# A change to a kernel

A Trainium2 kernel in raw Bass. Each change is traced through the code before it is run; then its result is given, and at the end why.

## The inputs

From the reference program:

~~~python
kernel_name = 'mk_vit_tower_d2_tok_img1024_r4_a0db8c'
~~~

The reference program's inputs, by name, type and shape:

~~~text
x: float32 [16, 3, 96, 96]
L0_tok_W_lin: float32 [256, 768]
L0_tok_b_lin: float32 [256]
L0_tok_class_token: float32 [1, 1, 256]
L0_tok_position_embeddings: float32 [1, 37, 256]
L0_attn_norm1_w: float32 [256]
L0_attn_norm2_w: float32 [256]
L0_attn_g_wq: float32 [256, 256]
L0_attn_g_kv_down: float32 [256, 64]
L0_attn_g_k_up: float32 [64, 64]
L0_attn_g_v_up: float32 [64, 64]
L0_attn_g_wo: float32 [256, 256]
L0_attn_l_wq: float32 [256, 256]
L0_attn_l_wk: float32 [256, 64]
L0_attn_l_wv: float32 [256, 64]
L0_attn_l_wo: float32 [256, 256]
L0_ffn_gate_w: float32 [32, 256]
L0_ffn_gate_bias: float32 [32]
L0_ffn_expert_gate: float32 [32, 128, 256]
L0_ffn_expert_up: float32 [32, 128, 256]
L0_ffn_expert_down: float32 [32, 256, 128]
L0_ffn_shared_gate: float32 [256, 256]
L0_ffn_shared_up: float32 [256, 256]
L0_ffn_shared_down: float32 [256, 256]
L1_attn_qkv_w: float32 [768, 256]
L1_attn_qkv_b: float32 [768]
L1_attn_out_w: float32 [256, 256]
L1_attn_out_b: float32 [256]
L1_ffn_w1: float32 [1024, 256]
L1_ffn_b1: float32 [1024]
L1_ffn_w2: float32 [256, 1024]
L1_ffn_b2: float32 [256]
~~~

## The kernel

This version passes the check below. Parts that the changes do not touch are left out, as marked.

~~~python
from contextlib import ExitStack
import concourse.bass as bass
from concourse import mybir
B = 16
PATCH, GRID = 16, 6
S = GRID * GRID + 1
T = B * S
D = 256
P = 128
C = D // P
KT = 3 * PATCH * PATCH // P
HEADS, KVH, HD = 16, 4, 16
LAT = 64
HALF = T // 2
HB = B // 2
PAIRS = B // 2
EP = 64
ROWS = 64 + S
TP = 640
HALFPOS = HEADS // 2
G4 = HEADS // KVH
VP = 2 * HD
EC = HEADS * S
EXPERTS, TOPK, GROUPS, PER_GROUP = 32, 8, 4, 8
SHARED = 2
UNITS = EXPERTS + SHARED
INNER = 128
EW = 3 * D
TT = 5
FF = 1024
FC = FF // P
DVE_CHUNKS, ACT_CHUNKS, POOL_CHUNKS = (4, 5), 4, (6, 7)
ROUTED_SCALING = 2.5
LN_EPS, RMS_EPS = 1e-5, 1e-6
START_BUSY = 16
BUSY = ((7, (0, 4, 14)), (0, (5, 0, 10)), (3, (5, 0, 8)), (7, (6, 4, 14)), (3, (5, 4, 10)))
LEAD = 3
QK_UNITS = ((0, 0), (1, 0), (2, 0), (2, 1), (0, 1), (1, 1))
ACT_VARIANTS = 2
WPIECES, VPIECES = 8, 8
WPIECE, VPIECE = C * FF // WPIECES, PAIRS * HEADS * 2 * (HD + 1) // VPIECES
VZ = 1 + VPIECES + 2
QP, MIN_RANGE = 127.0, 1e-6
ROUND = 1.5 * 2.0 ** 23
CONST_COLS, VEC_COLS = {}, {}
def _columns(table, widths):
    at = 0
    for name, width in widths:
        table[name] = (at, at + width)
        at += width
    return at
NCONST = _columns(CONST_COLS, [
# ... lines 53 to 55 left out
NVEC = _columns(VEC_COLS, [
    ("pos", C * S), ("base", C * S), ("norm1", C), ("norm2", C), ("qkv_b", 6), ("out_b", C),
    ("b1", FC), ("b2", C), ("gate_bias", EXPERTS)])
NBF = P + S
def program(nc, x, w_lin, consts, consts_bf, vecs, g_wq, g_down, g_k, g_v, g_wo, l_wq, l_wk, l_wv, l_wo,
            gate_w, experts, qkv_w, out_w, w1, w2, weights, out):
    f32, f32r, bf16 = mybir.dt.float32, mybir.dt.float32r, mybir.dt.bfloat16
    ALU, ACT, AX = mybir.AluOpType, mybir.ActivationFunctionType, mybir.AxisListType
    with ExitStack() as ctx:
        def sb(name, shape, dt=f32):
            return ctx.enter_context(nc.sbuf_tensor(name, shape, dt))
        def sem(name):
            return ctx.enter_context(nc.semaphore(name))
# ... lines 69 to 82 left out
        OT = G4 * PAIRS * S
# ... lines 84 to 87 left out
        w1_sb = sb("w1_sb", [P, C * FF])
        w2_sb = sb("w2_sb", [P, FC * D])
# ... lines 90 to 93 left out
        xc = sb("xc", [P, C, T])
        sq = sb("sq", [P, C, T])
        x0 = sb("x0", [P, C, T])
        xn = sb("xn", [P, C, TP])
        ars = sb("ars", [P, T])
        ars0 = sb("ars0", [P, T])
        var = sb("var", [P, T])
        nt = sb("nt", [P, T])
# ... lines 102 to 104 left out
        PAIRCOLS = C * 4 * 2 * S
# ... lines 106 to 120 left out
        on = sb("on", [P, 2, 2, P])
# ... lines 122 to 142 left out
        NRING = 4
# ... lines 144 to 156 left out
        pk = sb("pk", [P, 4])
# ... lines 158 to 163 left out
        eps = sb("eps", [P, 4])
        spare = sb("spare", [P, 16])
        rc = sb("rc", [P, G4 * S])
        psum = ctx.enter_context(nc.psum_tensor("psum", [P, 8, 512], f32))
        ps = [psum[:, i, :] for i in range(8)]
        def const(name, rows=P):
            a, b = CONST_COLS[name]
            return cst[0:rows, a:b]
        def vector(name):
            a, b = VEC_COLS[name]
            return vec[:, a:b]
        ident_bf = cstb[:, 0:P]
        causal_bf = cstb[:, P:P + S]
        def half(hf):
            return slice(hf * HALF, (hf + 1) * HALF)
        def image(b):
            return slice(b * S, (b + 1) * S)
# ... lines 181 to 183 left out
        s_wo_w = sem("output_weights_loaded")
        s_ffw = sem("ffn_weights_loaded")
        s_moe_w = sem("router_and_last_attention_weights_loaded")
        s_ring = [sem(f"expert_loaded{i}") for i in range(NRING)]
        s_init = sem("buffers_initialised")
        s_vz = sem("zeros_and_ones_beside_the_values_ready")
        s_zero = sem("zeros_for_warming_up")
        s_tok = sem("embedding_summed")
        s_h = sem("stream_ready")
        s_mean = sem("mean_summed")
        s_cent = sem("tokens_centred")
        s_sq = sem("squares_ready")
        s_var = sem("variance_summed")
        s_ars = sem("table_rsqrt_ready")
        s_xw = sem("tokens_weighted")
        s_xn = sem("normalised_ready")
        s_x0 = sem("attention_stream_ready")
        s_lat = sem("latent_summed")
        s_latv = sem("latent_copied")
        s_proj = sem("qk_projected")
        s_qcp = sem("qk_copied")
        s_swap = sem("qk_rows_exchanged")
        s_rope = sem("rope_products_ready")
        s_rsum = sem("rope_summed")
        s_rscaled = sem("rope_scaled")
        s_qsq = sem("qk_squares_ready")
        s_qms = sem("qk_mean_square_summed")
        s_qars = sem("qk_table_rsqrt_ready")
        s_qars2 = sem("qk_table_rsqrt_squared")
# ... lines 213 to 253 left out
        s_pk = sem("peaks_ready")
# ... lines 255 to 274 left out
        s_pool_own = sem("pool_step")
        block = ctx.enter_context(nc.Block())
        NPROJ = 3 * 2
        def cent_count(n, hf):
            return 2 * {0: 0, 2: 1, 3: 2, 4: 3}[n] + hf + 1
        def score_bank(a, p):
            return 4 + 2 * (p % 2) if a < 2 else 6
        def head_at(hd):
            return hd // 4 % 2 * HALFPOS + hd // 8 * 4 + hd % 4
        def variants(engine, dst, src, p, c):
            shape = [P, 4, 2 * S]
            return engine.tensor_tensor(dst[:, p % 2, c, :, :],
                                        src[:, c, 2 * p * S:2 * (p + 1) * S].unsqueeze(1).broadcast_to(shape),
                                        const("onehot4").unsqueeze(2).broadcast_to(shape), ALU.mult)
        def store_weights(engine, q):
            engine.dma_start(weights.rearrange("e (t q k) -> e t q k", t=TT, q=4)[:, :, q, :], wtr[32 * q:32 * q + 32, :, :])\
                .then_inc(s_wout, 16)
        @block.sync
        def _(sp):
# ... lines 294 to 298 left out
            sp.dma_start(lv_sb[:], l_wv).then_inc(s_attn_w[1], 16)
            sp.dma_start(w1_sb[:], w1).then_inc(s_ffw, 16)
            sp.dma_start(w2_sb[:], w2).then_inc(s_ffw, 16)
            sp.wait_ge(s_tok, 2)
            sp.dma_start(wo_sb, g_wo).then_inc(s_wo_w, 16)
# ... lines 304 to 311 left out
            def load_expert(u, expert):
                i = u % NRING
                sp.wait_ge(s_wsh, u + 1 - NRING)
                sp.wait_ge(s_wsl, u + 1 - NRING)
                sp.dma_start(ring[i], expert).then_inc(s_ring[i], 16)
            def spread_weights(i, row):
                sp.dma_start(wb[:, i, :], row.broadcast_to([P, T])).then_inc(s_wb[i], 16)
            for u in range(NRING, 2 * NRING):
                load_expert(u, experts[u, :, :])
# ... lines 321 to 341 left out
            for hf in range(2):
                sp.wait_ge(s_fin, 2 * hf + 1)
                sp.dma_start(out[:, 0, half(hf)], x0[:, 0, half(hf)]).then_inc(s_out, 16)
            sp.wait_ge(s_out, 64)
        @block.gpsimd
        def _(pool):
            nc.gpsimd.memset(eps[:, 0:1], LN_EPS).then_inc(s_init, 1)
            nc.gpsimd.memset(eps[:, 1:2], RMS_EPS * LN_EPS / (1.0 + RMS_EPS)).then_inc(s_init, 1)
            nc.gpsimd.memset(eps[:, 2:3], RMS_EPS).then_inc(s_init, 1)
            nc.gpsimd.memset(xn[:, :, T:TP], 0.0).then_inc(s_init, 1)
            nc.gpsimd.memset(latent[:, T:TP], 0.0).then_inc(s_init, 1)
            nc.gpsimd.memset(qt[:, :, T:TP], 0.0).then_inc(s_init, 1)
            nc.gpsimd.memset(e[:, :, EC:], 1.0).then_inc(s_init, 1)
            def norm_weighted(n, weight):
                src = x0 if n == 1 else xc
                for hf in range(2):
                    if n == 1:
                        pool.wait_ge(s_x0, 2 + hf + 1)
                    else:
                        pool.wait_ge(s_cent, cent_count(n, hf))
                    for c in range(C):
                        ins = nc.gpsimd.tensor_scalar(xn[:, c, half(hf)], src[:, c, half(hf)],
                                                      weight[:, c:c + 1], 0.0, ALU.mult, ALU.add)
                    ins.then_inc(s_xw, 1)
            def rope_sums(a):
                for u in range(NPROJ):
                    n = a * NPROJ + u
                    pool.wait_ge(s_rope, n + 1)
                    if n >= 2:
                        pool.wait_ge(s_qk, n - 1)
                    nc.gpsimd.tensor_tensor(rt[:, u % 2, :], ra[:, u % 2, :], rb[:, u % 2, :], ALU.add)\
                        .then_inc(s_rsum, 1)
                    pool.wait_ge(s_rsum, n + 1)
                    pool.wait_ge(s_qars, n + 1)
                    nc.gpsimd.tensor_tensor(rt[:, u % 2, :], rt[:, u % 2, :], rs[:, u % 2, :], ALU.mult)\
                        .then_inc(s_rscaled, 1)
            pool.wait_ge(s_tok, 2)
            nc.gpsimd.memset(region[:, OT:OT + V4], 0.0).then_inc(s_vz, 1)
            norm_weighted(0, vector("norm1"))
            rope_sums(0)
            norm_weighted(1, vector("norm2"))
            rope_sums(1)
            def low_part(u, i):
                pool.wait_ge(s_wsh, u + 1)
                nc.gpsimd.tensor_tensor(wl[i], ring[i], wh[i].bitcast(f32), ALU.subtract)\
                    .then_inc(s_wsl, 1)
            def activation_low_part(n, j):
                pool.wait_ge(s_ah, n + 1)
                nc.gpsimd.tensor_tensor(al[:, j, :], act[:, j, :], ah[:, j, :].bitcast(f32), ALU.subtract)\
                    .then_inc(s_alp, 1)
            for i in range(NRING):
                low_part(i, i)
            for n in range(2 * SHARED):
                activation_low_part(n, n % 2)
            def quantise_piece(k):
                w, wq_ = ((w1_sb, w1q), (w2_sb, w2q))[k // WPIECES]
                cols = slice(k % WPIECES * WPIECE, (k % WPIECES + 1) * WPIECE)
                nc.gpsimd.tensor_scalar(w[:, cols], w[:, cols], inv[:, k // WPIECES:k // WPIECES + 1], ROUND,
                                        ALU.mult, ALU.add).then_inc(s_wqt, 1)
                pool.wait_ge(s_wqt, k + 1)
                nc.gpsimd.tensor_scalar(wq_[:].rearrange("p c n -> p (c n)")[:, cols], w[:, cols], 1.0, -ROUND,
                                        ALU.mult, ALU.add).then_inc(s_wq, 1)
            def clear_piece(k):
                cols = slice(k * VPIECE, (k + 1) * VPIECE)
                nc.gpsimd.memset(region[:, cols], 0.0).then_inc(s_vz, 1)
            for u in range(NRING, UNITS):
                low_part(u, u % NRING)
                k = u - NRING
                if k == 0:
                    pool.wait_ge(s_sc, 1)
                    pool.wait_ge(s_wo, 4)
                if k < 2 * WPIECES:
                    quantise_piece(k)
                elif k < 2 * WPIECES + VPIECES:
                    clear_piece(k - 2 * WPIECES)
                elif k == 2 * WPIECES + VPIECES:
                    pool.wait_ge(s_vz, 1 + VPIECES)
                    pool.wait_ge(s_wsl, u + 1)
                    for b in range(2):
                        nc.gpsimd.memset(v16[64 * b:64 * b + S, :, :, b, HD:HD + 1], 1.0).then_inc(s_vz, 1)
                    pool.wait_ge(s_vz, VZ)
            pool.wait_ge(s_qkev, 4)
            for p in range(PAIRS):
                if p >= 2:
                    pool.wait_ge(s_s, 2 * PAIRS + p - 1)
                for c in range(C):
                    ins = variants(nc.gpsimd, qvar, qt, p, c)
                    if c == C - 1:
                        ins.then_inc(s_qvar, 1)
            pool.wait_ge(s_sc, 5)
            for i, ch in enumerate(POOL_CHUNKS):
                nc.gpsimd.tensor_scalar(hid[:, ch, :], hid[:, ch, :], inv[:, 3:4], ROUND, ALU.mult, ALU.add)\
                    .then_inc(s_hqs, 1)
                pool.wait_ge(s_hqs, i + 1)
                nc.gpsimd.tensor_scalar(hidq[:, ch, :], hid[:, ch, :], 1.0, -ROUND, ALU.mult, ALU.add)\
                    .then_inc(s_hqp, 1)
        @block.scalar
        def _(act_e):
            own = [0]
            def link(ins):
                own[0] += 1
                ins.then_inc(s_act_own, 1)
                act_e.wait_ge(s_act_own, own[0])
            for k in range(LEAD):
                act_e.dma_start(w_lin_sb[:, k, :], w_lin[:, k, :]).then_inc(s_x[k], 16)
            act_e.dma_start(cst[:], consts).then_inc(s_cst, 16)
            act_e.dma_start(vec[:], vecs).then_inc(s_cst, 16)
            act_e.dma_start(nt[:, 0:NBF], consts_bf).then_inc(s_cst, 16)
            for k in range(LEAD, KT):
                act_e.dma_start(w_lin_sb[:, k, :], w_lin[:, k, :]).then_inc(s_x[k], 16)
# ... lines 452 to 456 left out
            warmed = [0]
            def load_table(func):
                k = warmed[0]
                warmed[0] += 1
                nc.scalar.activation(spare[:, k:k + 1], eps[:, 0:1], func)
            def norm(n, mean=True, eps_at=0):
                load_table(ACT.Abs_reciprocal_sqrt)
                for hf in range(2):
                    if mean:
                        act_e.wait_ge(s_cent, cent_count(n, hf))
                        src = xc
                    else:
                        act_e.wait_ge(s_x0, 2 + hf + 1)
                        src = x0
                    nc.scalar.activation(sq[:, :, half(hf)], src[:, :, half(hf)], ACT.Square).then_inc(s_sq, 1)
                for hf in range(2):
                    act_e.wait_ge(s_var, 2 * n + hf + 1)
                    nc.scalar.activation(ars[:, half(hf)], ps[2 + hf][:, 0:HALF], ACT.Abs_reciprocal_sqrt,
                                         bias=eps[:, eps_at:eps_at + 1]).then_inc(s_ars, 1)
            def layer_norm_scale(hf):
                act_e.wait_ge(s_xn, hf + 1)
                nc.scalar.activation(var[:, half(hf)], ps[2 + hf][:, 0:HALF], ACT.Copy)
                nc.scalar.activation(ars0[:, half(hf)], ps[2 + hf][:, 0:HALF], ACT.Abs_reciprocal_sqrt,
                                     bias=eps[:, 0:1]).then_inc(s_ars, 1)
            def latent_copied(hf):
                act_e.wait_ge(s_lat, hf + 1)
                nc.scalar.activation(latent[:, half(hf)], ps[2 + hf][0:LAT, 0:HALF], ACT.Copy).then_inc(s_latv, 1)
            def key_variants(a, hf):
                act_e.wait_ge(s_qk, a * NPROJ + QK_UNITS.index((2, hf)) + 1)
                if a == 1:
                    act_e.wait_ge(s_s, PAIRS)
                for g in range(ACT_VARIANTS):
                    ins = nc.scalar.activation(km[:, 0, g, half(hf)], sq[:, 0, half(hf)], ACT.Copy,
                                               scale=const("onehot4")[:, g:g + 1])
                ins.then_inc(s_km, 1)
            def qk_units(a):
                for u in range(NPROJ + 1):
                    n = a * NPROJ + u
                    if a == 0 and u < 2:
                        layer_norm_scale(u)
                    if a == 0 and 1 <= u < 3:
                        latent_copied(u - 1)
                    if u < NPROJ:
                        act_e.wait_ge(s_proj, n + 1)
                        if n >= 2:
                            act_e.wait_ge(s_swap, n - 1)
                        nc.scalar.activation(qcopy[:, u % 2, :], ps[4 + 2 * (u % 2)][:, 0:HALF], ACT.Copy)\
                            .then_inc(s_qcp, 1)
                        nc.scalar.activation(sq2[:, u % 2, :], ps[4 + 2 * (u % 2)][:, 0:HALF], ACT.Square)\
                            .then_inc(s_qsq, 1)
                    if u >= 1:
                        m = n - 1
                        act_e.wait_ge(s_qms, m + 1)
                        if m >= 2:
                            act_e.wait_ge(s_qk, m - 1)
                        nc.scalar.activation(rs[:, (u - 1) % 2, :], ps[(u - 1) % 2][:, 0:HALF],
                                             ACT.Abs_reciprocal_sqrt, bias=eps[:, 2:3]).then_inc(s_qars, 1)
                        act_e.wait_ge(s_qars, m + 1)
                        nc.scalar.activation(rs2[:, (u - 1) % 2, :], rs[:, (u - 1) % 2, :], ACT.Square)\
                            .then_inc(s_qars2, 1)
                    if u >= 2 and QK_UNITS[u - 2][0] == 2:
                        key_variants(a, QK_UNITS[u - 2][1])
            def outputs_copied(g):
                act_e.wait_ge(s_ott, 2 * g + 2)
                src = ps[2 + g % 2][:].rearrange("p (i w) -> p i w", i=4)
                for c in range(C):
                    dst = ot[:, c, 4 * g * S:4 * (g + 1) * S].rearrange("p (i s) -> p i s", i=4)
                    ins = nc.scalar.activation(dst, src[:, :, 64 * c:64 * c + S], ACT.Identity,
                                               bias=vector("qkv_b")[:, 4 + c:5 + c])
                ins.then_inc(s_ot, 1)
            def last_key_variants(p):
                if p >= 2:
                    act_e.wait_ge(s_sq_s, p - 1)
                for g in range(4):
                    ins = nc.scalar.activation(kvar[:, p % 2, 1, g, :], kt[:, 1, 2 * p * S:2 * (p + 1) * S], ACT.Copy,
                                               scale=const("onehot4")[:, g:g + 1])
                ins.then_inc(s_kvar1, 1)
# ... lines 534 to 551 left out
            for a in range(2):
# ... lines 553 to 564 left out
                attention(a)
            def high_part(u, i, r, reused=True):
                act_e.wait_ge(s_ring[i], r * 16 + 16)
                if reused:
                    act_e.wait_ge(s_down, 2 * (u - NRING + 1))
                    act_e.wait_ge(s_wsl, u - NRING + 1)
                nc.scalar.activation(wh[i], ring[i], ACT.Copy).then_inc(s_wsh, 1)
            AHEAD = 2
            for i in range(NRING):
# ... lines 574 to 576 left out
            for hf in range(2):
                act_e.wait_ge(s_xn, 4 + hf + 1)
                nc.scalar.activation(xh[:, :, half(hf)], xn[:, :, half(hf)], ACT.Copy).then_inc(s_xh, 1)
            act_e.wait_ge(s_log, 1)
            nc.scalar.activation(sig[:].rearrange("p t n -> p (t n)"), ps[6][:, 0:TT * EXPERTS], ACT.Sigmoid)\
                .then_inc(s_sig, 1)
            load_table(ACT.Silu)
            def expert_unit(n, j, gate, bank=4):
                act_e.wait_ge(s_g, n + 1)
                nc.scalar.activation(gate, ps[bank][:, 0:HALF], ACT.Silu).then_inc(s_sg, 1)
                act_e.wait_ge(s_act, n + 1)
                nc.scalar.activation(ah[:, j, :], act[:, j, :], ACT.Copy).then_inc(s_ah, 1)
            for i in range(SHARED):
                for j in range(2):
# ... lines 591 to 615 left out
            for hf in range(2):
                for c in range(C):
                    act_e.wait_ge(s_qkps, 4 * hf + c + 1)
                    nc.scalar.activation(qt[:, c, half(hf)], ps[4 + 2 * c + hf][:, 0:HALF], ACT.Identity,
                                         bias=vector("qkv_b")[:, c:c + 1]).then_inc(s_qkev, 1)
            for b in range(4):
                if b == 0:
# ... lines 623 to 637 left out
            for ch in range(FC):
                act_e.wait_ge(s_f1, ch + 1)
                bank = 4 + 2 * (ch % 2)
                nc.scalar.activation(hid[:, ch, :].rearrange("p (h t) -> p h t", h=2), psum[:, bank:bank + 2, 0:HALF],
                                     ACT.Gelu, bias=b1s[:, ch:ch + 1], scale=sxw[:, 0:1]).then_inc(s_hid, 1)
            act_e.wait_ge(s_sc, 5)
            for ch in range(ACT_CHUNKS):
                nc.scalar.activation(hid[:, ch, :], hid[:, ch, :], ACT.Copy, bias=ROUND, scale=inv[:, 3:4])\
                    .then_inc(s_hs, 1)
            for hf in range(2):
                act_e.wait_ge(s_fin, 2 * hf + 2)
                act_e.dma_start(out[:, 1, half(hf)], x0[:, 1, half(hf)]).then_inc(s_out, 16)
        @block.vector
        def _(dve):
            own = [0]
            def link(ins):
                own[0] += 1
                ins.then_inc(s_dve, 1)
                dve.wait_ge(s_dve, own[0])
            def bc(ap, dims):
                return ap.broadcast_to(dims)
            def newton(y, v, t, eps_at, factor=1.0):
                link(nc.vector.scalar_tensor_tensor(t, v, eps[:, eps_at:eps_at + 1], y, ALU.add, ALU.mult))
                link(nc.vector.scalar_tensor_tensor(t, t, -0.5 * factor, y, ALU.mult, ALU.mult))
                link(nc.vector.scalar_tensor_tensor(y, t, 1.5 * factor, y, ALU.add, ALU.mult))
            def centre(n):
                for hf in range(2):
                    dve.wait_ge(s_mean, cent_count(n, hf))
                    nc.vector.tensor_tensor(xc[:, :, half(hf)], h[:, :, half(hf)],
                                            bc(ps[hf][:, 0:HALF].unsqueeze(1), [P, C, HALF]), ALU.subtract)\
                        .then_inc(s_cent, 1)
            def norm_apply(n, count, eps_at=0, factor=1.0):
                for hf in range(2):
                    dve.wait_ge(s_ars, count + hf + 1)
                    t, y = nt[:, half(hf)], ars[:, half(hf)]
                    link(nc.vector.scalar_tensor_tensor(t, ps[2 + hf][:, 0:HALF], eps[:, eps_at:eps_at + 1], y,
                                                        ALU.add, ALU.mult))
                    link(nc.vector.scalar_tensor_tensor(t, t, -0.5 * factor, y, ALU.mult, ALU.mult))
                    link(nc.vector.scalar_tensor_tensor(t, t, 1.5 * factor, y, ALU.add, ALU.mult))
                    if n < 2:
                        dve.wait_ge(s_xw, 2 * n + hf + 1)
                    nc.vector.tensor_tensor(xn[:, :, half(hf)], (xn if n < 2 else xc)[:, :, half(hf)],
                                            bc(t.unsqueeze(1), [P, C, HALF]), ALU.mult).then_inc(s_xn, 1)
            def layer_norm_stream(hf):
                dve.wait_ge(s_ars, 2 + hf + 1)
                newton(ars0[:, half(hf)], var[:, half(hf)], nt[:, half(hf)], 0)
                for c in range(C):
                    ins = nc.vector.tensor_tensor(x0[:, c, half(hf)], xc[:, c, half(hf)], ars0[:, half(hf)],
                                                  ALU.mult)
                ins.then_inc(s_x0, 1)
            def reduce_peaks(k, n, bank, count):
                dve.wait_ge(s_pkt, count)
                nc.vector.tensor_reduce(pk1[0:1, k:k + n], ps[bank][0:1, 0:n * P].rearrange("p (n c) -> p n c", n=n),
                                        AX.X, ALU.max).then_inc(s_pk1, 1)
            def scales_of(k, n, bank, count):
                dve.wait_ge(s_pkb, count)
                link(nc.vector.tensor_scalar(scale[:, k:k + n], ps[bank][:, 0:n], MIN_RANGE, 1.0 / QP,
                                             ALU.max, ALU.mult))
                return nc.vector.reciprocal(inv[:, k:k + n], scale[:, k:k + n])
            def qk_units(a):
                names = (("cos_g", "sin_g"), ("cos_l", "sin_l"))[a]
                cos, sin = (bc(const(x).unsqueeze(1), [P, HB, S]) for x in names)
                def images(ap):
                    return ap.rearrange("p (b s) -> p b s", s=S)
                for u in range(NPROJ + 1):
                    n = a * NPROJ + u
                    if u < NPROJ:
                        dve.wait_ge(s_swap, n + 1)
                        b0 = 4 + 2 * (u % 2)
                        if n >= 2:
                            dve.wait_ge(s_rsum, n - 1)
                        nc.vector.tensor_tensor(images(rb[:, u % 2, :]), images(ps[b0 + 1][:, 0:HALF]), sin,
                                                ALU.mult)
                        dve.wait_ge(s_qsq, n + 1)
                        nc.vector.tensor_tensor(images(ra[:, u % 2, :]), images(ps[b0][:, 0:HALF]), cos,
                                                ALU.mult).then_inc(s_rope, 1)
                    if u >= 1:
                        w, k = u - 1, (u - 1) % 2
                        dve.wait_ge(s_qars2, n)
                        t = ps[k][:, 0:HALF]
                        link(nc.vector.scalar_tensor_tensor(t, t, eps[:, 2:3], rs2[:, k, :], ALU.add, ALU.mult))
                        dve.wait_ge(s_rscaled, n)
                        j, hf = QK_UNITS[w]
                        dst = qt[:, j, half(hf)] if j < 2 else sq[:, 0, half(hf)]
                        ins = nc.vector.scalar_tensor_tensor(dst, t, -3.0, rt[:, k, :], ALU.add, ALU.mult)
                        ins.then_inc(s_qk, 1)
                    if u >= 2 and QK_UNITS[u - 2][0] == 2:
                        hf = QK_UNITS[u - 2][1]
                        for g in range(ACT_VARIANTS, 4):
                            ins = nc.vector.tensor_scalar(km[:, 0, g, half(hf)], sq[:, 0, half(hf)],
                                                          const("onehot4")[:, g:g + 1], None, ALU.mult)
                        ins.then_inc(s_kmv, 1)
            def normalise_grouped(a, p):
                n = a * PAIRS + p
                dve.wait_ge(s_o, n + 1)
                bank = ps[p % 2]
                if n >= 1:
                    dve.wait_ge(s_on, n)
                link(nc.vector.reciprocal(rc[:], bank[:, G4 * S:2 * G4 * S]))
                nc.vector.tensor_tensor(ot4[:, :, p * S:(p + 1) * S],
                                        bank[:, 0:G4 * S].rearrange("p (g s) -> p g s", g=G4),
                                        rc[:].rearrange("p (g s) -> p g s", g=G4), ALU.mult).then_inc(s_on, 1)
            def normalise_outputs(p):
# ... lines 741 to 749 left out
                nc.vector.tensor_tensor(on[:, p % 2, :, :].rearrange("p b (h d) -> p h b d", h=HALFPOS),
                                        o[:, :, :, 0:HD],
                                        bc(den.unsqueeze(3), [P, HALFPOS, 2, HD]), ALU.mult).then_inc(s_on, 1)
            nc.vector.memset(zeros[:], 0.0).then_inc(s_zero, 1)
            dve.wait_ge(s_cst, 48)
            nc.vector.tensor_copy(cstb[:], nt[:, 0:NBF]).then_inc(s_init, 1)
            link(nc.vector.tensor_tensor(posb[:].rearrange("p c s -> p (c s)"), vector("pos"), vector("base"),
                                         ALU.add))
            for hf in range(2):
                dve.wait_ge(s_tok, hf + 1)
                for c in range(C):
                    ins = nc.vector.tensor_tensor(
                        h[:, c, half(hf)].rearrange("p (b s) -> p b s", s=S),
                        ps[2 * c + hf][:, 0:HALF].rearrange("p (b s) -> p b s", s=S),
                        bc(posb[:, c, :].unsqueeze(1), [P, HB, S]), ALU.add)
                ins.then_inc(s_h, 1)
            centre(0)
            norm_apply(0, 0, 1, (1.0 + RMS_EPS) ** -0.5)
            for a in range(2):
                if a == 1:
                    norm_apply(1, 4, 2)
                qk_units(a)
                for p in range(PAIRS):
                    normalise_grouped(a, p)
                    if a == 0 and p in (1, 3):
                        layer_norm_stream(p // 2)
                    if a == 1 and p == 1:
                        dve.wait_ge(s_ffw, 32)
                    if a == 1 and p in (1, 4):
                        nc.vector.tensor_reduce(pk[:, p // 4:p // 4 + 1], (w1_sb, w2_sb)[p // 4][:], AX.X, ALU.max,
                                                apply_absolute_value=True).then_inc(s_pk, 1)
                for hf in range(2):
                    dve.wait_ge(s_wo, 2 * a + hf + 1)
                    for m in range(C):
                        dst, src = (z[:, m, half(hf)].rearrange("p (q b s) -> p q b s", b=2, s=S)
                                    for z in ((x0, tmp)[a], x0))
                        ins = nc.vector.tensor_tensor(
                            dst, src, ps[4 + 2 * m + hf][:, 0:HALF].rearrange("p (b q s) -> p q b s", b=2, s=S),
                            ALU.add)
                    if a == 0:
                        ins.then_inc(s_x0, 1)
                    else:
                        link(ins)
                        nc.vector.tensor_tensor(h[:, :, half(hf)], h[:, :, half(hf)], tmp[:, :, half(hf)], ALU.add)\
                            .then_inc(s_h, 1)
            centre(2)
            reduce_peaks(0, 2, 6, 1)
            norm_apply(2, 6)
            for hf in range(2):
                dve.wait_ge(s_xh, hf + 1)
                nc.vector.tensor_tensor(xl[:, :, half(hf)], xn[:, :, half(hf)], xh[:, :, half(hf)].bitcast(f32),
                                        ALU.subtract).then_inc(s_xs, 1)
            scales_of(0, 2, 7, 1).then_inc(s_sc, 1)
            def shared_product(n, j):
                dve.wait_ge(s_sg, n + 1)
                dve.wait_ge(s_u, n + 1)
                nc.vector.tensor_tensor(act[:, j, :], sg[:, j, :], ps[5 + 2 * j][:, 0:HALF], ALU.mult).then_inc(s_act, 1)
            dve.wait_ge(s_sig, 1)
            bias = bc(vector("gate_bias").unsqueeze(1), [P, TT, EXPERTS])
            link(nc.vector.tensor_tensor(choice[:], sig[:], bias, ALU.add))
            for t in range(TT):
                for g in range(GROUPS):
                    ins = nc.vector.max(top[:, t, g, :], choice[:, t, g * PER_GROUP:(g + 1) * PER_GROUP])
            link(ins)
            link(nc.vector.tensor_tensor(gsum[:], top[:, :, :, 0], top[:, :, :, 1], ALU.add))
            mine = bc(gsum[:].unsqueeze(3), [P, TT, GROUPS, GROUPS])
            others = bc(gsum[:].unsqueeze(2), [P, TT, GROUPS, GROUPS])
            nc.vector.tensor_tensor(gcmp[:], others, mine, ALU.is_gt)
            link(nc.vector.tensor_tensor(geq[:], others, mine, ALU.is_equal))
# ... lines 819 to 850 left out
            def expert_unit(n, j, gate, weight):
                dve.wait_ge(s_sg, n + 1)
                nc.vector.tensor_tensor(gu[:, j, :], gate, weight, ALU.mult).then_inc(s_mulc, 1)
                dve.wait_ge(s_u, n + 1)
                dve.wait_ge(s_mulc, n + (1 - 2 * SHARED))
                nc.vector.tensor_tensor(act[:, j, :], gu[:, j, :], ps[5][:, 0:HALF], ALU.mult).then_inc(s_act, 1)
                dve.wait_ge(s_ah, n + 1)
                nc.vector.tensor_tensor(al[:, j, :], act[:, j, :], ah[:, j, :].bitcast(f32), ALU.subtract)\
                    .then_inc(s_al, 1)
# ... lines 860 to 910 left out
            nc.vector.tensor_reduce(pk[:, 2:3], xn[:, :, 0:T], AX.XY, ALU.max, apply_absolute_value=True)\
                .then_inc(s_pk, 1)
            reduce_peaks(2, 1, 7, 2)
            scales_of(2, 1, 7, 2).then_inc(s_sc, 1)
# ... lines 915 to 924 left out
            link(ins)
            nc.vector.tensor_reduce(pk[:, 3:4], peak[:], AX.X, ALU.max).then_inc(s_pk, 1)
            reduce_peaks(3, 1, 3, 3)
            scales_of(3, 1, 3, 3).then_inc(s_sc, 1)
# ... lines 929 to 949 left out
        def _(pe):
            def mm(out_, lhsT, rhs, start, stop):
                return nc.tensor.matmul(out_, lhsT, rhs, start=start, stop=stop, skip_group_check=True)
            def keep_busy(bank, count, lhsT=ident_bf, rhs=cstb[:, 0:1].broadcast_to([P, HALF])):
                for _ in range(count):
                    mm(ps[bank][:, 0:HALF], lhsT, rhs, True, True)
            def norm(n, mean=True):
                spare_bank, busy = BUSY[n]
                if n:
# ... lines 959 to 975 left out
            def latent_sums(hf):
                pe.wait_ge(s_xn, hf + 1)
                pe.wait_ge(s_ars, 2 + hf + 1)
                for c in range(C):
                    ins = mm(ps[2 + hf][0:LAT, 0:HALF], down_sb[:, c, :], xn[:, c, half(hf)], c == 0, c == C - 1)
                ins.then_inc(s_lat, 1)
            def qk_units(a):
                for u in range(NPROJ + 1):
                    n = a * NPROJ + u
                    if u < NPROJ:
                        j, hf = QK_UNITS[u]
                        if a == 0 and 1 <= u < 3:
                            latent_sums(u - 1)
                        pe.wait_ge(s_xn, 2 * a + hf + 1)
                        if a == 0 and j == 2:
                            pe.wait_ge(s_latv, hf + 1)
                        if u >= 2:
                            pe.wait_ge(s_rope, n - 1)
                        bank = ps[4 + 2 * (u % 2)][:, 0:HALF]
                        if j == 2 and a == 0:
                            ins = mm(bank, gk_sb[:], latent[:, half(hf)], True, True)
                        else:
                            for c in range(C):
                                w = wq_sb[a][:, c, j * P:(j + 1) * P] if j < 2 else lk_sb[:, c, :]
                                ins = mm(bank, w, xn[:, c, half(hf)], c == 0, c == C - 1)
                        ins.then_inc(s_proj, 1)
                    if u >= 1:
                        pe.wait_ge(s_qsq, n)
                        if u >= 3:
                            pe.wait_ge(s_qk, n - 2)
                        mm(ps[(u - 1) % 2][:, 0:HALF], const("headmean"), sq2[:, (u - 1) % 2, :], True, True)\
                            .then_inc(s_qms, 1)
                    if u < NPROJ:
                        pe.wait_ge(s_qcp, n + 1)
                        mm(ps[4 + 2 * (u % 2) + 1][:, 0:HALF], const("swap"), qcopy[:, u % 2, :], True, True)\
                            .then_inc(s_swap, 1)
# ... lines 1012 to 1025 left out
            def scores(a, p):
                n = a * PAIRS + p
                b0 = score_bank(a, p)
                if a < 2:
                    if p >= 2:
                        pe.wait_ge(s_e, n - 1)
                    for gp in range(2):
                        rows = slice(64 * gp, 64 * gp + 64)
                        for b in range(2):
                            mm(ps[b0 + gp][64 * b:64 * b + 64, 0:HALFPOS * S].rearrange("p (h s) -> p h s", s=S),
                               ident_bf[rows, rows], causal_bf[rows, :].unsqueeze(1).broadcast_to([64, HALFPOS, S]),
                               True, False)
                else:
                    pe.wait_ge(s_dg, p + 1)
                    pe.wait_ge(s_qvar, p + 1)
                    if p >= 1:
                        pe.wait_ge(s_e, n)
                    for gp in range(2):
                        mm(ps[b0 + gp][0:ROWS, 0:HALFPOS * S], pairs_r[:, 0:ROWS],
                           dg[:, p % 2, gp * HALFPOS:(gp + 1) * HALFPOS, :].rearrange("p h s -> p (h s)"),
                           True, False)
                if a == 2:
                    for c in range(C):
                        cols = slice(c * 4 * S, (c + 1) * 4 * S)
                        for r in range(2):
                            rows = slice(64 * r, 64 * r + 64)
                            for b in range(2):
                                ins = mm(ps[b0 + r][64 * b:64 * b + S, cols].rearrange("p (g s) -> p g s", g=4),
                                         kt[rows, c, image(2 * p + b)],
                                         qvar[rows, p % 2, c, :, b * S:(b + 1) * S], False, True)
                    ins.then_inc(s_s, 1)
                    return
                for k in range(0, HALFPOS, 2):
                    for gp in range(2):
                        for b in range(2):
                            cols, rows = image(2 * p + b), slice(64 * gp, 64 * gp + 64)
                            out_ = ps[b0 + gp][64 * b:64 * b + S, :]
                            ins = mm(out_[:, k * S:(k + 2) * S].rearrange("p (c s) -> p c s", c=C),
                                     km[rows, 0, k // 2, cols], qt[rows, :, cols], False, True)
                ins.then_inc(s_s, 1)
# ... lines 1066 to 1079 left out
            def weighted_values(p):
                pe.wait_ge(s_e, 2 * PAIRS + p + 1)
                if p >= 2:
                    pe.wait_ge(s_on, 2 * PAIRS + p - 1)
                for hd in range(HEADS):
                    at = head_at(hd) * S
                    rows = slice(64 * (hd % 2), 64 * (hd % 2) + EP)
                    cols = slice(hd // 2 * 2 * (HD + 1), (hd // 2 + 1) * 2 * (HD + 1))
                    ins = mm(ps[p % 2][rows, cols], e[0:ROWS, p % 2, at:at + EP],
                             v16[0:ROWS, p, hd, :, :].rearrange("p b d -> p (b d)"), True, True)
                ins.then_inc(s_o, 1)
            def transposes(p):
                pe.wait_ge(s_on, 2 * PAIRS + p + 1)
                g = p // 2
                if p % 2 == 0 and g >= 2:
                    pe.wait_ge(s_ot, g - 1)
                for b in range(2):
                    at = ((p % 2) * 2 + b) * P
                    ins = nc.tensor.transpose(ps[2 + g % 2][:, at:at + P], on[:, p % 2, b, :], const("ident"))
                ins.then_inc(s_ott, 1)
            def project_grouped(a):
                N = HALF // 2
                for hf in range(2):
                    pe.wait_ge(s_on, a * PAIRS + PAIRS // 2 * (hf + 1))
                    for m in range(C):
                        for b in range(2):
                            for g in range(G4):
                                ins = mm(ps[4 + 2 * m + hf][:, b * N:(b + 1) * N], wo_sb[:, b, g, m * P:(m + 1) * P],
                                         ot4[:, g, hf * N:(hf + 1) * N], g == 0, g == G4 - 1)
                    ins.then_inc(s_wo, 1)
            def project_out():
                for hf in range(2):
                    pe.wait_ge(s_ot, 2 * (hf + 1))
                    for m in range(C):
                        for c in range(C):
                            ins = mm(ps[4 + 2 * m + hf][:, 0:HALF], outw_sb[:, c, m * P:(m + 1) * P],
                                     ot[:, c, half(hf)], c == 0, c == C - 1)
                    ins.then_inc(s_wo, 1)
            def half_ready(a, hf):
                pe.wait_ge(s_qk, a * NPROJ + (NPROJ // 2, NPROJ)[hf])
                pe.wait_ge(s_km, 2 * a + hf + 1)
                pe.wait_ge(s_kmv, 2 * a + hf + 1)
            def attention(a):
                lead = 1 if a == 2 else 0
                for p in range(PAIRS + 2 + lead):
                    if a == 2 and p < PAIRS:
                        row_scores(p)
                    if a == 2 and p == lead:
                        pe.wait_ge(s_v, 6)
                    if a < 2 and p == PAIRS // 2:
                        half_ready(a, 1)
                    if 0 <= p - lead < PAIRS:
                        scores(a, p - lead)
                    if 0 <= p - lead - 1 < PAIRS:
                        if a < 2 and p == 1:
                            pe.wait_ge(s_v, a + 1)
                            pe.wait_ge(s_qk, NPROJ * (a + 1))
                        if a < 2:
                            grouped_values(a, p - 1)
                        else:
                            weighted_values(p - 2)
                    if a == 2 and 0 <= p - lead - 2:
                        transposes(p - 3)
            def peak_rows(k, n, bank, count):
                pe.wait_ge(s_pk, count)
                for q in range(n):
                    ins = mm(ps[bank][0:1, q * P:(q + 1) * P], pk[:, k + q:k + q + 1], const("ident"), True, True)
                ins.then_inc(s_pkt, 1)
            def peak_broadcast(k, n, bank, count):
                pe.wait_ge(s_pk1, count)
                mm(ps[bank][:, 0:n], const("ones", 1), pk1[0:1, k:k + n], True, True).then_inc(s_pkb, 1)
            pe.wait_ge(s_zero, 1)
            keep_busy(7, START_BUSY, zeros[:, 0:P], zeros[:, 0:HALF])
            for k in range(KT):
                pe.wait_ge(s_x[k], 32)
# ... lines 1155 to 1186 left out
            def seed(m):
                for hf in range(2):
                    mm(ps[2 * m + hf][:, 0:HALF], const("ident"), h[:, m, half(hf)], True, False)
# ... lines 1190 to 1200 left out
            def three(out_, parts_w, parts_x, start, stop):
                (w_hi, w_lo), (x_hi, x_lo) = parts_w, parts_x
                mm(out_, w_hi, x_hi, start, False)
                mm(out_, w_hi, x_lo, False, False)
                return mm(out_, w_lo, x_hi, False, stop)
# ... lines 1206 to 1271 left out
            pe.wait_ge(s_down, 2 * UNITS)
            mm(ps[7][0:1, 0:1], const("ones")[:, 0:1], const("ones")[:, 0:1], True, True).then_inc(s_acc, 1)
            norm(3)
            for hf in range(2):
# ... lines 1276 to 1334 left out
    def put(name, a):
        lo, hi = CONST_COLS[name]
        c[:, lo:hi] = a
# ... lines 1338 to 1362 left out
    def chunks(w):
        k, n = w.shape
        return np.ascontiguousarray(w.reshape(k // P, P, n).transpose(1, 0, 2))
# ... lines 1366 to 1370 left out
    def put(name, rows):
        lo, hi = VEC_COLS[name]
        v[:, lo:hi] = rows.reshape(P, hi - lo)
# ... lines 1374 to 1389 left out
    def by_group(w):
        rows = w.reshape(KVH, C, 2, HD, D).transpose(0, 3, 2, 1, 4).reshape(KVH, HD, G4, D)
        padded = np.zeros((KVH, 2, HD, 2, G4, D), w.dtype)
        for b in range(2):
            padded[:, b, :, b] = rows
        return padded.reshape(P, 2, G4, D)
# ... lines 1396 to 1416 left out
_ORDER = ["x", "w_lin", "consts", "consts_bf", "vecs", "g_wq", "g_down", "g_k", "g_v", "g_wo", "l_wq", "l_wk",
          "l_wv", "l_wo", "gate_w", "experts", "qkv_w", "out_w", "w1", "w2"]
def kernel(**inputs):
# ... lines 1420 to 1425 left out
    args = [nc.dram_tensor(f"in_{k}", arrays[k].shape, mybir.dt.from_np(arrays[k].dtype), kind="ExternalInput").ap()
            for k in _ORDER]
    out = nc.dram_tensor("out", (P, C, T), mybir.dt.float32, kind="ExternalOutput").ap()
    weights = nc.dram_tensor("weights", (EXPERTS, TT * P), mybir.dt.float32, kind="Internal").ap()
# ... lines 1430 to 1434 left out
~~~

## The check

Each version is built for the chip and then run in the instruction-level simulator with its race detector on. The run must end, and the outputs must be finite and agree with the reference within bounds. A version can fail by a data race, a semaphore race, a deadlock, NaN or inf, wrong values, a read of memory that it has not written, or a refusal by the build. The simulator fills memory that was never written with NaN and refuses most reads of bytes that still belong to an earlier tile.

## Change 1, to the kernel above

~~~diff
--- before.py
+++ after.py
@@ -35,6 +35,7 @@
 START_BUSY = 16
 BUSY = ((7, (0, 4, 14)), (0, (5, 0, 10)), (3, (5, 0, 8)), (7, (6, 4, 14)), (3, (5, 4, 10)))
 LEAD = 3
+ATTENTION_BUSY = 12
 QK_UNITS = ((0, 0), (1, 0), (2, 0), (2, 1), (0, 1), (1, 1))
 ACT_VARIANTS = 2
 WPIECES, VPIECES = 8, 8
@@ -197,6 +198,7 @@
         s_ars = sem("table_rsqrt_ready")
         s_xw = sem("tokens_weighted")
         s_xn = sem("normalised_ready")
+        s_x0s = sem("attention_stream_normalised")
         s_x0 = sem("attention_stream_ready")
         s_lat = sem("latent_summed")
         s_latv = sem("latent_copied")
@@ -356,7 +358,7 @@
                 src = x0 if n == 1 else xc
                 for hf in range(2):
                     if n == 1:
-                        pool.wait_ge(s_x0, 2 + hf + 1)
+                        pool.wait_ge(s_x0, hf + 1)
                     else:
                         pool.wait_ge(s_cent, cent_count(n, hf))
                     for c in range(C):
@@ -375,10 +377,26 @@
                     pool.wait_ge(s_qars, n + 1)
                     nc.gpsimd.tensor_tensor(rt[:, u % 2, :], rt[:, u % 2, :], rs[:, u % 2, :], ALU.mult)\
                         .then_inc(s_rscaled, 1)
+            own = [0]
+            def link(ins):
+                own[0] += 1
+                ins.then_inc(s_pool_own, 1)
+                pool.wait_ge(s_pool_own, own[0])
+            def layer_norm_stream(hf):
+                pool.wait_ge(s_ars, 2 + hf + 1)
+                y, v, t = ars0[:, half(hf)], var[:, half(hf)], nt[:, half(hf)]
+                link(nc.gpsimd.tensor_tensor(t, v, y, ALU.mult))
+                link(nc.gpsimd.tensor_tensor(t, t, y, ALU.mult))
+                link(nc.gpsimd.tensor_scalar(t, t, -0.5, 1.5, ALU.mult, ALU.add))
+                link(nc.gpsimd.tensor_tensor(t, t, y, ALU.mult))
+                nc.gpsimd.tensor_tensor(x0[:, :, half(hf)], xc[:, :, half(hf)],
+                                        t.unsqueeze(1).broadcast_to([P, C, HALF]), ALU.mult).then_inc(s_x0s, 1)
             pool.wait_ge(s_tok, 2)
             nc.gpsimd.memset(region[:, OT:OT + V4], 0.0).then_inc(s_vz, 1)
             norm_weighted(0, vector("norm1"))
             rope_sums(0)
+            for hf in range(2):
+                layer_norm_stream(hf)
             norm_weighted(1, vector("norm2"))
             rope_sums(1)
             def low_part(u, i):
@@ -466,7 +484,7 @@
                         act_e.wait_ge(s_cent, cent_count(n, hf))
                         src = xc
                     else:
-                        act_e.wait_ge(s_x0, 2 + hf + 1)
+                        act_e.wait_ge(s_x0, hf + 1)
                         src = x0
                     nc.scalar.activation(sq[:, :, half(hf)], src[:, :, half(hf)], ACT.Square).then_inc(s_sq, 1)
                 for hf in range(2):
@@ -475,7 +493,7 @@
                                          bias=eps[:, eps_at:eps_at + 1]).then_inc(s_ars, 1)
             def layer_norm_scale(hf):
                 act_e.wait_ge(s_xn, hf + 1)
-                nc.scalar.activation(var[:, half(hf)], ps[2 + hf][:, 0:HALF], ACT.Copy)
+                nc.scalar.activation(var[:, half(hf)], ps[2 + hf][:, 0:HALF], ACT.Identity, bias=eps[:, 0:1])
                 nc.scalar.activation(ars0[:, half(hf)], ps[2 + hf][:, 0:HALF], ACT.Abs_reciprocal_sqrt,
                                      bias=eps[:, 0:1]).then_inc(s_ars, 1)
             def latent_copied(hf):
@@ -656,10 +674,6 @@
                 dve.wait_ge(s_dve, own[0])
             def bc(ap, dims):
                 return ap.broadcast_to(dims)
-            def newton(y, v, t, eps_at, factor=1.0):
-                link(nc.vector.scalar_tensor_tensor(t, v, eps[:, eps_at:eps_at + 1], y, ALU.add, ALU.mult))
-                link(nc.vector.scalar_tensor_tensor(t, t, -0.5 * factor, y, ALU.mult, ALU.mult))
-                link(nc.vector.scalar_tensor_tensor(y, t, 1.5 * factor, y, ALU.add, ALU.mult))
             def centre(n):
                 for hf in range(2):
                     dve.wait_ge(s_mean, cent_count(n, hf))
@@ -678,13 +692,8 @@
                         dve.wait_ge(s_xw, 2 * n + hf + 1)
                     nc.vector.tensor_tensor(xn[:, :, half(hf)], (xn if n < 2 else xc)[:, :, half(hf)],
                                             bc(t.unsqueeze(1), [P, C, HALF]), ALU.mult).then_inc(s_xn, 1)
-            def layer_norm_stream(hf):
-                dve.wait_ge(s_ars, 2 + hf + 1)
-                newton(ars0[:, half(hf)], var[:, half(hf)], nt[:, half(hf)], 0)
-                for c in range(C):
-                    ins = nc.vector.tensor_tensor(x0[:, c, half(hf)], xc[:, c, half(hf)], ars0[:, half(hf)],
-                                                  ALU.mult)
-                ins.then_inc(s_x0, 1)
+            def weight_peak(k, w):
+                nc.vector.tensor_reduce(pk[:, k:k + 1], w[:], AX.X, ALU.max, apply_absolute_value=True).then_inc(s_pk, 1)
             def reduce_peaks(k, n, bank, count):
                 dve.wait_ge(s_pkt, count)
                 nc.vector.tensor_reduce(pk1[0:1, k:k + n], ps[bank][0:1, 0:n * P].rearrange("p (n c) -> p n c", n=n),
@@ -771,15 +780,13 @@
                 qk_units(a)
                 for p in range(PAIRS):
                     normalise_grouped(a, p)
-                    if a == 0 and p in (1, 3):
-                        layer_norm_stream(p // 2)
-                    if a == 1 and p == 1:
-                        dve.wait_ge(s_ffw, 32)
-                    if a == 1 and p in (1, 4):
-                        nc.vector.tensor_reduce(pk[:, p // 4:p // 4 + 1], (w1_sb, w2_sb)[p // 4][:], AX.X, ALU.max,
-                                                apply_absolute_value=True).then_inc(s_pk, 1)
+                if a == 0:
+                    dve.wait_ge(s_ffw, 32)
+                    weight_peak(0, w1_sb)
                 for hf in range(2):
                     dve.wait_ge(s_wo, 2 * a + hf + 1)
+                    if a == 0:
+                        dve.wait_ge(s_x0s, hf + 1)
                     for m in range(C):
                         dst, src = (z[:, m, half(hf)].rearrange("p (q b s) -> p q b s", b=2, s=S)
                                     for z in ((x0, tmp)[a], x0))
@@ -792,6 +799,8 @@
                         link(ins)
                         nc.vector.tensor_tensor(h[:, :, half(hf)], h[:, :, half(hf)], tmp[:, :, half(hf)], ALU.add)\
                             .then_inc(s_h, 1)
+                if a == 0:
+                    weight_peak(1, w2_sb)
             centre(2)
             reduce_peaks(0, 2, 6, 1)
             norm_apply(2, 6)
@@ -1132,6 +1141,8 @@
                         scores(a, p - lead)
                     if 0 <= p - lead - 1 < PAIRS:
                         if a < 2 and p == 1:
+                            if a == 0:
+                                keep_busy(3, ATTENTION_BUSY)
                             pe.wait_ge(s_v, a + 1)
                             pe.wait_ge(s_qk, NPROJ * (a + 1))
                         if a < 2:
~~~

### Trace

1. The diff, in order.
   - Constant `ATTENTION_BUSY = 12`; new semaphore `s_x0s`.
   - Pool `norm_weighted(1)` and ACT `norm(mean=False)` lower the `s_x0` wait from `2 + hf + 1` to `hf + 1`.
   - Pool gains `link` on `s_pool_own` and `layer_norm_stream`, which touches `ars0`, `var`, `nt`, `xc`, `x0`. It runs between `rope_sums(0)` and `norm_weighted(1)`.
   - ACT writes `var` with `Identity` and bias `eps[:, 0:1]` in place of `Copy`.
   - DVE loses `newton` and `layer_norm_stream`, and gains `weight_peak`.
   - The `w1_sb` and `w2_sb` peaks move to attention 0, with the `s_ffw` 32 wait. The residual add waits on `s_x0s`.
   - PE gets `keep_busy(3, ATTENTION_BUSY)` in attention 0 at `p == 1`, on PSUM bank 3.

2. Are the `s_x0` counts right? Formerly `layer_norm_stream` added 1 and 2, and the residual adds 3 and 4. Now only `if a == 0: ins.then_inc(s_x0, 1)` increments: hf=0 gives 1, hf=1 gives 2. Both printed waiters ask `hf + 1`, so they still mean that the residual half is finished. The PE lines of `norm` are left out, and whether they wait on `s_x0` cannot be read. The two printed waiters were lowered together.

3. Are the Pool inputs ready? `pool.wait_ge(s_ars, 2 + hf + 1)` asks 3, then 4. `norm(0)` yields 1 and 2, and `layer_norm_scale(0)` and `(1)` yield 3 and 4 on the `ars0` write. `norm(1)` is behind these on ACT, so nothing else can supply 3 or 4. `var` is written by the preceding ACT instruction, which carries no increment. The Trainium skill's PSUM page calls the ScalarE queue strict FIFO, and the increment comes from the later ACT write. So `var` precedes `ars0`, which is the edge DVE relied on formerly. `xc` comes from `centre(0)`, and Pool has already waited `s_cent` for both halves in `norm_weighted(0)`.

4. Does `nt` collide? DVE `norm_apply(0)` uses `nt[:, half(hf)]` and ends with an `s_xn` increment on the multiply that reads `t`. ACT `layer_norm_scale(hf)` waits `s_xn` at `hf + 1` before raising `s_ars` to 3 + hf. Pool therefore starts after DVE is finished with that half. The next DVE writer is `norm_apply(1, 4, 2)`, which waits `s_ars` 5. ACT gives 5 only after both squares, which need `s_x0` 1 and 2, which DVE gives after `s_x0s` 1 and 2. Pool's last read of `t` carries `s_x0s`. Both directions are ordered. The initial `consts_bf` DMA into `nt[:, 0:NBF]` was copied out by DVE long before.

5. Does Pool order its own chain? Each of the first four instructions goes through `link`: `s_pool_own` reaches 1, 2, 3, 4 for hf=0 and 5 to 8 for hf=1, with a wait after each. The final multiply follows the fourth wait. `s_pool_own` has no other use in the wholly printed Pool block. Operands are all SBUF: `var`, `ars0`, `nt`, `xc`, `x0`. GpSimd has no PSUM port, and the bank had been copied to `var`. The shapes are [128, 296], and [128, 2, 296] with `t` broadcast over dim 1; `variants` passes the same kind of broadcast on Pool.

6. Is the arithmetic the same? `var` now holds v+eps through Identity with bias. The steps are t=(v+eps)y, then t·y, then 1.5−0.5(v+eps)y², then times y. That is the old Newton result with eps counted once. The old `ars0` update in place has no other printed reader; x0 is `xc * t`.

7. Does DVE read `x0` too early? `dve.wait_ge(s_x0s, hf + 1)` sits before the adds. The Pool increment covers both chunks of that half in one instruction. The `(q b s)` regrouping stays inside `half(hf)`, which holds 8 images. The add writes `x0` in place, and Pool's next read, in `norm_weighted(1)`, waits `s_x0`.

8. Can this deadlock? Pool reaches `layer_norm_stream` after `rope_sums(0)`, which depends on DVE and ACT `qk_units(0)` only. Those precede DVE's `s_x0s` wait. DVE's `s_ffw` 32 wait needs the two SP DMAs, which are issued before SP waits `s_tok`. No cycle appears. Removing DVE's `s_ars` 3/4 waits leaves its attention work dependent on its own `s_o` and `s_on`.

9. Do the moved peaks hold? `w1_sb` and `w2_sb` are loaded by the two `s_ffw` DMAs, and 32 means both landed. `s_pk` still goes 1, 2 for columns 0 and 1 before `reduce_peaks(0, 2, 6, 1)`. Quantising overwrites `w1_sb` only after `s_sc` 1, which follows that reduction. Closed.

10. Is bank 3 free at `keep_busy(3, 12)`? Its earlier readers:
    - DVE `norm_apply(0)` half 1, before `s_xn` 2, on which PE waits.
    - ACT `layer_norm_scale(1)`, before `s_ars` 4, on which PE waits in `latent_sums(1)`.
    - ACT `latent_copied(1)`, before `s_latv` 2, on which PE waits at u=3, unit (2, 1).

    Scores at p=0 use banks 4 and 5, at p=1 banks 6 and 7; grouped outputs use `ps[p % 2]`, banks 0 and 1. The operands `ident_bf` and `cstb` are long initialised.

11. Could the values of attention 0 sit in bank 3? The busy matmuls come before `pe.wait_ge(s_v, a + 1)`, so a reader of the value bank may still be active then. Eight pairs of 64 columns would fill 512 columns, one bank, and one `s_v` increment per grouped attention fits a single bank. Which bank is left out. Bank 2 would be harmless; bank 3 would be a race on whatever reads it. No printed line shows bank 3 in use there.

12. Weighing. The stream normalisation, its counts, its scratch `nt` and the two peaks are ordered by printed lines. The riskiest new access is the PE write of bank 3, whose printed readers close through `s_latv` 2; the value bank stays unseen. If it were bank 3, a data race would come first. The printed lines show no fault, so the forecast is a pass with that reserve.

Verdict before the run: it passes the check (chance of passing: 77 in 100).

### Result

The version passed the check. It also gave the right result on a Trainium2 chip.

## Why change 1 passed

A near version failed with a semaphore race:

~~~text
SemaphoreRace: DVE (I-1172) waits for semaphore $128 attention_stream_ready >= 2, which can be met by Pool (I-266) (incremented it to 2) and also by DVE (I-1169) (incremented it to 3): on hardware the wait may pass after either.
~~~

From that version to this one:

~~~diff
--- before.py
+++ after.py
@@ -199,4 +199,5 @@
         s_xw = sem("tokens_weighted")
         s_xn = sem("normalised_ready")
+        s_x0s = sem("attention_stream_normalised")
         s_x0 = sem("attention_stream_ready")
         s_lat = sem("latent_summed")
@@ -358,5 +359,5 @@
                 for hf in range(2):
                     if n == 1:
-                        pool.wait_ge(s_x0, 2 + hf + 1)
+                        pool.wait_ge(s_x0, hf + 1)
                     else:
                         pool.wait_ge(s_cent, cent_count(n, hf))
@@ -390,5 +391,5 @@
                 link(nc.gpsimd.tensor_tensor(t, t, y, ALU.mult))
                 nc.gpsimd.tensor_tensor(x0[:, :, half(hf)], xc[:, :, half(hf)],
-                                        t.unsqueeze(1).broadcast_to([P, C, HALF]), ALU.mult).then_inc(s_x0, 1)
+                                        t.unsqueeze(1).broadcast_to([P, C, HALF]), ALU.mult).then_inc(s_x0s, 1)
             pool.wait_ge(s_tok, 2)
             nc.gpsimd.memset(region[:, OT:OT + V4], 0.0).then_inc(s_vz, 1)
@@ -484,5 +485,5 @@
                         src = xc
                     else:
-                        act_e.wait_ge(s_x0, 2 + hf + 1)
+                        act_e.wait_ge(s_x0, hf + 1)
                         src = x0
                     nc.scalar.activation(sq[:, :, half(hf)], src[:, :, half(hf)], ACT.Square).then_inc(s_sq, 1)
@@ -786,5 +787,5 @@
                     dve.wait_ge(s_wo, 2 * a + hf + 1)
                     if a == 0:
-                        dve.wait_ge(s_x0, hf + 1)
+                        dve.wait_ge(s_x0s, hf + 1)
                     for m in range(C):
                         dst, src = (z[:, m, half(hf)].rearrange("p (q b s) -> p q b s", b=2, s=S)
~~~

The riskiest place is the new cross-engine handoff of `x0`. Pool now writes the normalised stream, and DVE then adds the residual in place.

Two lines keep it right: Pool's `.then_inc(s_x0s, 1)` and DVE's `dve.wait_ge(s_x0s, hf + 1)`. Only Pool increments `s_x0s`, so 2 can only mean that both Pool halves are done. `s_x0` is left to the DVE residual adds alone, and Pool and ACT wait for `hf + 1` on it.

The near version put both on `s_x0`. After Pool's first half (1), the DVE add of half 0 could make it 2 before Pool's second half did. DVE's half 1 wait, `attention_stream_ready >= 2`, would then pass with the second half of `x0` not yet written by Pool. The message names this pair: Pool (I-266), which incremented it to 2, and DVE (I-1169), which incremented it to 3. A wait for a count is at fault when it can also be met by an increment that it did not count, in place of a counted one, and that increment is ordered neither after the wait nor after the increments that it counted; DVE's increment for half 0 comes before the wait and is not ordered after Pool's second.

In the starting kernel DVE made every `s_x0` increment, in the order of its one queue, so the counts 1 to 4 had one incrementing engine.

The scratch `nt` holds too: ACT raises `s_ars` to 3 and 4 only after `s_xn` 1 and 2, and `norm_apply(1, 4, 2)` needs `s_ars` 5, which follows both residual halves.

The trace in hindsight. The forecast was right. Steps 2 and 7 decided it: `s_x0` is raised by DVE only, and the adds wait for Pool's `s_x0s`. Neither asked what sharing one semaphore would do, which is the fault the near version shows.

Step 10 is incomplete: "Its earlier readers:" lists three, but ACT's `ars` activation in `norm(0)` and the DVE embedding add (`ps[2 * c + hf]`, c=1, hf=1) also read bank 3. Both precede DVE's `s_xn` 2, so the conclusion stands.

Step 3 infers from queue order that `var` has landed when `ars0` is signalled.

Step 11 guessed at the value bank from left-out lines. The pass shows no conflict on bank 3 in the simulator, and the chip result was right.

To carry over. When a producer moves to another engine while the old engine still increments the same semaphore, check whether a wait between their increments can be met by one that is ordered neither after the wait nor after the increments it counts; here a separate semaphore for the moved producer, with the later waits recounted, closed it.
